# A change to a kernel

A Trainium2 kernel in raw Bass. Each change is traced through the code before it is run; then its result is given, and at the end why.

## The inputs

From the reference program:

~~~python
kernel_name = 'mk_flamingo_gated_d4_seqx_r8_c6f1cf'
~~~

The reference program's inputs, by name, type and shape:

~~~text
x: float32 [4, 256, 128]
ctx_1024: float32 [4, 256, 128]
mask_BxSxS2_bk0: bool [4, 256, 256]
g_xattn: float32 [4]
g_ffn: float32 [4]
L0_xattn_Wq: float32 [128, 128]
L0_xattn_Wk: float32 [128, 128]
L0_xattn_Wv: float32 [128, 128]
L0_xattn_Wo: float32 [128, 128]
L0_ffn_W_Q: float32 [128, 128]
L0_ffn_W_K: float32 [128, 128]
L0_ffn_W_O: float32 [128, 128]
L0_ffn_W_inv: float32 [128, 128]
L0_ffn_V_fwd: float32 [8, 128, 64]
L0_ffn_W_fwd: float32 [8, 128, 64]
L0_ffn_U_fwd: float32 [8, 128, 64]
L0_ffn_b_fwd: float32 [8, 128]
L0_ffn_V_inv: float32 [8, 128, 64]
L0_ffn_W_inv_exp: float32 [8, 128, 64]
L0_ffn_U_inv: float32 [8, 128, 64]
L0_ffn_b_inv: float32 [8, 128]
L0_ffn_router_w1: float32 [128, 128]
L0_ffn_router_b1: float32 [128]
L0_ffn_router_w2: float32 [8, 128]
L0_ffn_router_b2: float32 [8]
L0_ffn_alpha_bi: float32 []
L0_ffn_expert_bias: float32 [8]
L1_xattn_Wq: float32 [1024, 128]
L1_xattn_Wkv: float32 [2048, 128]
L1_xattn_Wo: float32 [128, 1024]
L1_xattn_nbias: float32 [1]
L1_ffn_centroids: float32 [8, 128]
L1_ffn_gamma: float32 [8, 128]
L1_ffn_beta: float32 [8, 128]
L1_ffn_W1: float32 [8, 512, 128]
L1_ffn_b1: float32 [8, 512]
L1_ffn_W2: float32 [8, 128, 512]
L1_ffn_b2: float32 [8, 128]
L2_ffn_kernel: float32 [128, 128]
L2_ffn_bias: float32 [128]
L2_ffn_a: float32 [128, 16]
L2_ffn_b: float32 [16, 128]
L3_xattn_ln_l_w: float32 [128]
L3_xattn_ln_l_b: float32 [128]
L3_xattn_ln_c_w: float32 [128]
L3_xattn_ln_c_b: float32 [128]
L3_xattn_Wq: float32 [128, 1024]
L3_xattn_Wkv: float32 [128, 2048]
L3_xattn_Wo: float32 [1024, 128]
L3_xattn_bo: float32 [128]
L3_ffn_gate_w: float32 [8, 128]
L3_ffn_gate_k: float32 [8, 128, 512]
L3_ffn_up_k: float32 [8, 128, 512]
L3_ffn_down_k: float32 [8, 512, 128]
L3_ffn_sh_gate: float32 [128, 256]
L3_ffn_sh_up: float32 [128, 256]
L3_ffn_sh_down: float32 [256, 128]
~~~

## The kernel

This version passes the check below. Parts that the changes do not touch are left out, as marked.

~~~python
from contextlib import ExitStack
import numpy as np
import concourse.bass as bass
from concourse import mybir
F32 = mybir.dt.float32
F32R = mybir.dt.float32r
U8 = mybir.dt.uint8
ALU = mybir.AluOpType
ACT = mybir.ActivationFunctionType
AX = mybir.AxisListType
P = 128
B, S, D = 4, 256, 128
T = B * S
NT = T // P
H = 16
HALF = 512
E = 8
BLK = 32
GH = P // BLK
NG = H // GH
DH8 = D // H
DH = 64
NQ = 4
# ... lines 24 to 26 left out
EPS = 1e-5
IEPS = 1e-32
CLIP = 11.0
ROUND = 12582912.0
SMALL = {}
# ... lines 32 to 43 left out
W_A = 2 * P
W_F0 = 4 * P
W_B = 4 * QW
W_F1 = 1024
W_F3 = 1536
W_SH = 768
NF = 4
class Order:
    def __init__(self, eng, sem):
        self.eng, self.sem = eng, sem
        self.base, self.i, self.per, self.local = 0, None, 0, 0
# ... lines 55 to 60 left out
    def done(self, ins):
        ins.then_inc(self.sem, 1)
        if self.i is None:
            self.base += 1
        else:
            self.local += 1
        return ins
    def wait(self):
        self.eng.wait_ge(self.sem, self.base if self.i is None else self.i * self.per + (self.base + self.local))
    def step(self, ins):
        self.done(ins)
        self.wait()
START = 4
class Signal:
    def __init__(self, sem, per, passes):
        self.sem, self.per, self.passes = sem, per, passes
    def at(self, call, i, k):
        return i * self.per + (call * self.per * self.passes + k + START)
def build(nc, x, ctx_tok, ctx_t, mask, small, wa0, wf0, wb1, wf1, wa2, wb3, wf3, out):
    stack = ExitStack()
    with stack:
        def sb(name, shape, dt=F32):
            return stack.enter_context(nc.sbuf_tensor(name, shape, dt))
        def sem(name):
            return stack.enter_context(nc.semaphore(name))
        sm = sb("small_operands", [P, N_SMALL])
        res = sb("residual", [P, NT, D])
        xn = sb("normed_tokens", [P, NT, D])
        xf = sb("normed_t", [P, T])
        xh = sb("normed_t_high", [P, T], F32R)
        xl = sb("normed_t_low", [P, T], F32R)
        out_t = sb("sublayer_out_t", [P, T])
        ctok = sb("context_tokens", [P, NT, D])
        ch = sb("context_t_high", [P, T], F32R)
        cl = sb("context_t_low", [P, T], F32R)
        gate = sb("tanh_gates", [P, 8])
        mask_u8 = sb("mask_bytes", [P, 2 * T], U8)
        w_floor_t = sb("score_floor", [P, 1])
        w_floor = w_floor_t[:, :]
        stats = sb("ln_stats", [P, NT, 6])
        mv = sb("ln_mean_var", [P, NT, 2])
        ve = sb("ln_var_eps", [P, NT])
        mhalf = sb("minus_half", [P, NT])
        rs = sb("ln_rstd", [P, NT])
        rt = sb("ln_newton", [P, NT])
        raw_a = sb("raw_a", [P, E * W_F1])
        raw_b = sb("raw_b", [P, E * W_F3 + W_SH])
        RA0, RF0 = 0, NG * W_A
        RB3 = 0
        RB1, RA2, CAP = 0, NQ * W_B, NQ * W_B + NG * W_A
        cap = raw_b[:, CAP:CAP + B * 2 * S].rearrange("p (b k q) -> p b k q", b=B, k=2)
        NWF, NWR = 8192, 9472
        wf = sb("work", [P, NWF])
        wr = sb("work_split", [P, NWR], F32R)
        def col(name, a=0, n=None):
            at, width = SMALL[name]
            return sm[:, at + a:at + (width if n is None else a + n)]
        ident = col("ident")
        ps = stack.enter_context(nc.psum_tensor("banks", [P, 8, HALF], F32))
        def bank(i, n=1):
            return ps[:, i, :] if n == 1 else ps[:, i:i + n, :].rearrange("p a b -> p (a b)")
        def half(t, h):
            return t[:, h * HALF:(h + 1) * HALF]
        def mm3(o, w, m, start=True, stop=True):
# ... lines 125 to 131 stand in the diff
        s_gate = sem("gates_ready")
        s_ctx = sem("context_split")
        s_ve = sem("ln_variance_ready")
        s_pow = sem("ln_power_ready")
        s_xn = sem("ln_tile_ready")
        s_xt = sem("ln_half_transposed")
        s_xf = sem("ln_half_copied")
        s_xs = sem("ln_half_split")
        s_rt = sem("out_half_back")
        s_vp = sem("values_tile_product")
        s_va = sem("values_ready")
        s_out = sem("stored")
        s_pcl, s_clear = sem("parts_cleared"), sem("feed_forward_cleared")
        s_res = sem("residual_done")
        s_ot, s_oc = sem("heads_transposed"), sem("heads_copied")
        def signals(prefix, passes, **per):
# ... lines 148 to 226 stand in the diff
        s_ainit = sem("a_cleared")
        a_y, a_yf, a_ky = wr[:, 0:1024], wr[:, 1024:2048], wr[:, 2048:3072]
# ... lines 229 to 238 left out
        a_att = wf[:, 7168:8192].rearrange("p (t d) -> p t d", t=NT)
        a_att_t = wf[:, 1024:2048]
# ... lines 241 to 248 left out
        def small_pe(pe, c, m):
            def at(i, name, k):
                pe.wait_ge(A[name].sem, A[name].at(c, i, k))
            def project(i, x, k):
                h = x % 2
                at(i, "w", 2 * (x // 2) + 2)
                if k:
                    at(i, "y", 2 * x + 1)
                src = (half(ch, h), half(cl, h)) if k else (half(xh, h), half(xl, h))
                mm3(bank(5), (a_wh[:, k * P:(k + 1) * P], a_wl[:, k * P:(k + 1) * P]), src).then_inc(A["q"].sem, 1)
# ... lines 259 to 296 left out
                last.then_inc(A["rt"].sem, 1)
# ... lines 298 to 346 left out
            def at(i, name, k):
                act.wait_ge(A[name].sem, A[name].at(c, i, k))
# ... lines 349 to 352 left out
                nc.scalar.activation(half(a_hi, k), bank(5), ACT.Copy).then_inc(A["hi"].sem, 1)
# ... lines 354 to 368 left out
                nc.scalar.activation(half(a_raw, x % 2), bank(4), ACT.Copy).then_inc(A["raw"].sem, 1)
# ... lines 370 to 386 left out
        def small_weights(dve, c, i, raw, r0, loaded=None):
            if loaded is not None:
                dve.wait_ge(loaded, 16)
            wqk = raw[:, bass.ds(i * W_A + r0, 2 * P)]
            nc.vector.tensor_copy(a_wh, wqk).then_inc(A["w"].sem, 1)
            dve.wait_ge(A["w"].sem, A["w"].at(c, i, 1))
            nc.vector.tensor_tensor(a_wl, wqk, a_wh.bitcast(F32), ALU.subtract).then_inc(A["w"].sem, 1)
        def small_dve(dve, order, c, raw, r0, before_last=None):
            def at(i, name, k):
                dve.wait_ge(A[name].sem, A[name].at(c, i, k))
# ... lines 397 to 432 left out
                    .then_inc(A["att"].sem, 1)
# ... lines 434 to 476 left out
            slot(NG - 1, 1, False, False, False)
        def small_out_pe(pe):
            pe.wait_ge(A["att"].sem, A["att"].at(0, NG, 0))
            for h in range(2):
# ... lines 481 to 488 stand in the diff
                nc.scalar.activation(half(a_att_t, h), bank(h), ACT.Copy).then_inc(s_oc, 1)
        class Count:
            def __init__(self, name, total):
                self.sem, self.total = sem("w_" + name), total
            def wait(self, eng, c, n):
                if n > 0:
                    eng.wait_ge(self.sem, c * self.total + n)
        NG8 = 8 * NQ
        LAST = NQ - 1
        W = {n: Count(n, t) for n, t in dict(
            w=2 * NQ, qk=NG8, eh=NG8, el=NG8, vp=4 * NQ, va=4 * NQ, s=NG8, y=NG8, p=NG8, ps=NG8, pv=NG8, pvc=4 * NQ,
            dn=4 * NQ, rec=LAST + 4, row=16 * LAST, rb=32 * LAST, sp=4, nm=4 * LAST, at=4, o=2 * NQ, acc=2 * NQ).items()}
# ... lines 501 to 522 left out
        def wide_pe(pe, c, m, raw, r0):
            def at(name, n):
                W[name].wait(pe, c, n)
            def project(x):
                i, p, h = x // 4, x // 2 % 2, x % 2
                at("w", 2 * i + 2)
                at("el", 2 * x)
                for n in range(2):
                    w = [t[:, n * QW + p * P:n * QW + (p + 1) * P] for t in w_w[i % 2]]
                    src = (half(ch, h), half(cl, h)) if n else (half(xh, h), half(xl, h))
                    mm3(bank(6 + n), w, src).then_inc(W["qk"].sem, 1)
# ... lines 534 to 578 left out
                last.then_inc(W["sp"].sem, 1)
# ... lines 580 to 591 left out
            def body(i):
# ... lines 593 to 617 left out
                if ahead:
# ... lines 619 to 622 left out
                    for h in range(2):
                        at("acc", 2 * (i - 1) + h + 1)
                        wide_values(i + 1, 2 + h, 6 + h)
                else:
# ... lines 627 to 635 stand in the diff
            scores(1)
            for i in range(NQ):
                body(i)
        def wide_act(act, c, func, bias):
            def at(name, n):
                W[name].wait(act, c, n)
            def high(x):
# ... lines 643 to 645 left out
                nc.scalar.activation(half(w_q[0], h), bank(6), ACT.Copy).then_inc(W["eh"].sem, 1)
                at("qk", 2 * x + 2)
                nc.scalar.activation(half(w_k[0], h), bank(7), ACT.Copy).then_inc(W["eh"].sem, 1)
# ... lines 649 to 687 left out
        def wide_pool(pool, c):
            def add(g):
# ... lines 690 to 693 left out
                                        v[:, :, 1, :], ALU.add).then_inc(W["ps"].sem, 1)
# ... lines 695 to 706 left out
        def wide_spread(sp, c):
            for i in range(LAST):
# ... lines 709 to 712 left out
                for h in range(2):
                    rows = w_rows[8 * h:8 * (h + 1), :].rearrange("r q -> (r q)").unsqueeze(0)
                    sp.dma_start(w_rb[c][DH * h:DH * (h + 1), :], rows.to_broadcast((DH, 8 * S))).then_inc(W["rb"].sem, 16)
        def wide_weights(dve, c, i, raw, r0, loaded=None):
            if loaded is not None:
                dve.wait_ge(loaded, 16)
            wide_weights_high(dve, c, i, raw, r0)
            wide_weights_low(dve, c, i, raw, r0)
        def wide_weights_high(dve, c, i, raw, r0):
            qkv = raw[:, i * W_B + r0:i * W_B + r0 + 3 * QW]
            W["qk"].wait(dve, c, 8 * (i - 1))
            nc.vector.tensor_copy(w_w[i % 2][0], qkv).then_inc(W["w"].sem, 1)
        def wide_weights_low(dve, c, i, raw, r0):
# ... lines 726 to 732 stand in the diff
                h = x % 2
                at("eh", 2 * x + 1)
                nc.vector.tensor_tensor(half(w_q[1], h), bank(6), half(w_q[0], h).bitcast(F32), ALU.subtract)\
# ... lines 736 to 739 left out
            def bound(g):
# ... lines 741 to 744 left out
                if c == 0:
                    ins = nc.vector.scalar_tensor_tensor(
                        out=v, in0=s, scalar=w_floor, op0=ALU.max, op1=ALU.min,
                        in1=cap[:, g % 4, :, :].rearrange("p k q -> p (k q)").unsqueeze(1).to_broadcast((P, 2, HALF)))
                else:
                    ins = nc.vector.tensor_scalar(v, s, -8.0 * CLIP, 8.0 * CLIP, ALU.max, ALU.min)
# ... lines 751 to 766 left out
                nc.vector.tensor_tensor(v, v, bank(5), ALU.mult).then_inc(W["at"].sem, 1)
            def add(i, h):
# ... lines 769 to 771 left out
                nc.vector.tensor_tensor(r, r, bank(6 + h), ALU.add).then_inc(W["acc"].sem, 1)
            def body(i):
                ahead = i < LAST
                for g in range(8):
# ... lines 776 to 790 left out
                    else:
                        if g % 2 == 0 and g:
                            normalise(g // 2 - 1)
                        if g == 4:
                            add(i - 1, 0)
                        if g == 6:
                            add(i - 1, 1)
                        if g % 2 == 1:
                            reciprocal(LAST + g // 2)
# ... lines 800 to 805 stand in the diff
            bound(0)
# ... lines 807 to 814 stand in the diff
                                                          op0=ALU.mult, op1=ALU.add))
            order.wait()
# ... lines 817 to 825 left out
        def split_stack(order, w, at, last=False):
            hi, lo = stk[:, :, at:at + E], stk[:, :, at + E:at + 2 * E]
            order.step(nc.vector.tensor_copy(hi.bitcast(F32R), w))
            ins = nc.vector.tensor_tensor(lo.bitcast(F32R), w, hi, ALU.subtract)
# ... lines 830 to 845 left out
        def softmax_dve(dve, order, n):
            order.step(nc.vector.tensor_reduce(mcol, lg, AX.X, ALU.max))
            nc.vector.tensor_tensor(lg, lg, mcol.unsqueeze(2).to_broadcast((P, NT, E)), ALU.subtract).then_inc(s_lx, 1)
            dve.wait_ge(s_le, n + 1)
            order.step(nc.vector.tensor_reduce(rcol, ex, AX.X, ALU.add))
            order.step(nc.vector.reciprocal(rcol, rcol))
            order.step(nc.vector.tensor_tensor(ex, ex, rcol.unsqueeze(2).to_broadcast((P, NT, E)), ALU.mult))
# ... lines 853 to 860 stand in the diff
            pe.wait_ge(s_st, n + 1)
            for t in range(NT):
                last = nc.tensor.transpose(ps[0:BLK, 6 + t // 4, (t % 4) * P:(t % 4 + 1) * P], stk[:, t, :], ident)
            last.then_inc(s_sk, 1)
        def stack_act(act, n, wt):
# ... lines 866 to 873 stand in the diff
        f_sel = [wr[:, 640 * b + 512:640 * b + 640] for b in range(4)]
        f_cum = wf[:, 0:1024]
# ... lines 876 to 912 left out
        def f0_pe(pe, m):
# ... lines 914 to 923 left out
            def at(i, name, k):
                pe.wait_ge(F[name].sem, F[name].at(0, i, k))
# ... lines 926 to 950 left out
            pe.wait_ge(s_xs, 2 * splits(m) + 2)
            pe.wait_ge(s_fc, 1)
# ... lines 953 to 958 left out
            f0_passes(pe, body)
# ... lines 960 to 967 stand in the diff
                nc.scalar.activation(f_h[br], bank(2 * br, 2), ACT.Gelu, bias=col("rb1")).then_inc(s_fh, 1)
            softmax_act(act, 0, src=lg2, dst=ex2)
            stack_act(act, 0, f_wt)
            for i in range(NKT):
                for n in range(4):
# ... lines 973 to 975 left out
                    nc.scalar.activation(f_xs[n % 2], bank(n % 2), ACT.Copy).then_inc(F["xs"].sem, 1)
            act.wait_ge(s_fb, 1)
            nc.scalar.activation(half(out_t, 0), bank(6), ACT.Copy).then_inc(s_fo, 1)
# ... lines 979 to 988 left out
        def f0_dve(dve, order):
# ... lines 990 to 996 left out
            def at(i, name, k):
                dve.wait_ge(F[name].sem, F[name].at(0, i, k))
# ... lines 999 to 1029 left out
            nc.vector.tensor_tensor(lg2, lg2, across(mcol2), ALU.subtract).then_inc(s_lx, 1)
# ... lines 1031 to 1035 left out
            hi, lo = [stk.rearrange("p t (b x e) -> p x b t e", b=2, x=2)[:, x] for x in range(2)]
            both = ex2.rearrange("p (b t) e -> p b t e", b=2)
            order.step(nc.vector.tensor_copy(hi.bitcast(F32R), both))
            nc.vector.tensor_tensor(lo.bitcast(F32R), both, hi, ALU.subtract).then_inc(s_st, 1)
            weigh(0, 0)
# ... lines 1041 to 1047 stand in the diff
        g_a = [(wr[:, 4096 + 1024 * k:4608 + 1024 * k], wr[:, 4608 + 1024 * k:5120 + 1024 * k]) for k in range(4)]
        g_wt = wr[:, 8192:9216]
# ... lines 1050 to 1055 left out
        PASSES = E // 2
# ... lines 1057 to 1060 left out
        def f1_shifts_pe(pe):
            pe.wait_ge(ld["f1"], 16)
            for e in range(E):
                for f in range(NF):
                    last = nc.tensor.matmul(ps[:, 4, e * NF + f:e * NF + f + 1],
                                            raw_a[:, e * W_F1 + f * P:e * W_F1 + (f + 1) * P], col("beta", e, 1),
# ... lines 1067 to 1074 stand in the diff
                    pe.wait_ge(G["w"].sem, G["w"].at(0, i, 5 * s + 5))
                pe.wait_ge(G["a"].sem, G["a"].at(0, i, max(0, n - 2)))
                mm3(ps[:, (0, 1, 2, 7)[n % 4], :], [v[:, f * P:(f + 1) * P] for v in g_w[s % 2]],
                    (half(xh, h), half(xl, h))).then_inc(G["up"].sem, 1)
            def body(i, last_pass):
                def at(name, k):
                    pe.wait_ge(G[name].sem, G[name].at(0, i, k))
# ... lines 1082 to 1089 left out
                for n in range(16):
                    if n + 2 < 16 or not last_pass:
                        up(i, n + 2)
                    if n % 8 == 2:
# ... lines 1094 to 1097 left out
                        last.then_inc(G["cb"].sem, 1)
                    down(n)
            pe.wait_ge(s_xs, 2 * splits(m) + 2)
            up(0, 0)
            up(0, 1)
# ... lines 1103 to 1110 stand in the diff
            def body(i, last_pass):
                def at(name, k):
                    act.wait_ge(G[name].sem, G[name].at(0, i, k))
                for n in range(16):
# ... lines 1115 to 1119 left out
                    nc.scalar.activation(g_af[n % 4], hidden, ACT.Relu, bias=b).then_inc(s_act, 1)
                    nc.scalar.activation(g_a[n % 4][0], hidden, ACT.Relu, bias=b).then_inc(G["a"].sem, 1)
# ... lines 1122 to 1131 left out
                    pool.wait_ge(G["acc"].sem, G["acc"].at(0, i, n - 1))
                    nc.gpsimd.tensor_tensor(half(out_t, h), half(out_t, h), g_t[h], ALU.add).then_inc(G["acc"].sem, 1)
            passes(pool, body)
        def f1_piece(dve, i, s, k):
# ... lines 1136 to 1140 left out
            if k == 0:
                ins = nc.vector.tensor_scalar(hi[:, 0:512], w1, gam, None, ALU.mult)
            elif k == 1:
                ins = nc.vector.tensor_copy(hi[:, 512:1024], w2)
            elif k == 2:
                dve.wait_ge(G["w"].sem, G["w"].at(0, i, 5 * s + 1))
                ins = nc.vector.scalar_tensor_tensor(out=lo[:, 0:512], in0=w1, scalar=gam,
                                                     in1=hi[:, 0:512].bitcast(F32), op0=ALU.mult, op1=ALU.subtract)
            elif k == 3:
                dve.wait_ge(G["w"].sem, G["w"].at(0, i, 5 * s + 2))
                ins = nc.vector.tensor_tensor(lo[:, 512:1024], w2, hi[:, 512:1024].bitcast(F32), ALU.subtract)
            else:
                nc.vector.tensor_tensor(g_b1[s], g_shift[:, bass.ds(i * (2 * NF) + s * NF, NF)], expert("b1", NF), ALU.add)
                ins = nc.vector.tensor_copy(g_sel[s], expert("sel_e", P))
            ins.then_inc(G["w"].sem, 1)
        def f1_first(dve):
            dve.wait_ge(ld["f1"], 16)
            for k in range(4):
                f1_piece(dve, 0, 0, k)
# ... lines 1160 to 1174 left out
            def step(i, n, last_pass=False):
                def at(name, k):
                    dve.wait_ge(G[name].sem, G[name].at(0, i, k))
                s = n // 8
                at("a", n + 1)
                at("dn", n - 3)
                nc.vector.tensor_tensor(g_a[n % 4][1], g_af[n % 4], g_a[n % 4][0].bitcast(F32), ALU.subtract)\
                    .then_inc(G["al"].sem, 1)
                if n % 4 == 1 and n > 1:
                    weigh(dve, i, (n - 5) // 4)
                for k in () if s == 1 and last_pass or n >= 16 else {2: (0, 1), 3: (2,), 4: (3, 4)}.get(n % 8, ()):
                    if k == 0:
                        at("dn", 8 * s)
                        at("cb", s)
                    if s == 0:
                        f1_piece(dve, i, 1, k)
                    else:
                        f1_piece(dve, i + 1, 0, k)
# ... lines 1193 to 1201 left out
                dve.wait_ge(G["acc"].sem, G["acc"].at(0, i, q - 1))
# ... lines 1203 to 1209 left out
        q_w = sb("quant_weights", [P, D])
# ... lines 1211 to 1218 left out
        def quant_dve(dve, order):
            dve.wait_ge(s_qa, 1)
            dve.wait_ge(s_ql, 1)
            scale, inv, w = q_s[2][:, :], q_s[3][:, :], q_w[:, :]
# ... lines 1223 to 1228 left out
            nc.vector.tensor_tensor(w, w, ps[:, 4, 0:D], ALU.add).then_inc(s_qw, 1)
        K = signals("f3", E // 2, w=10, gu=16, sg=16, a=16, ah=16, al=16, dn=16, cb=2, cc=2, t=4, acc=4)
# ... lines 1231 to 1237 left out
        k_cw = wf[:, 2048:3072]
        k_t = [wf[:, 3072 + 512 * k:3584 + 512 * k] for k in range(2)]
# ... lines 1240 to 1247 stand in the diff
                if h == 0 and f == 0:
                    if shared:
                        pe.wait_ge(s_kw, 2)
                    else:
                        pe.wait_ge(K["w"].sem, K["w"].at(0, i, 5 * (n // 8) + 5))
                pe.wait_ge(K["a"].sem, K["a"].at(0, i, n - 1))
# ... lines 1254 to 1256 left out
                last.then_inc(K["gu"].sem, 1)
            def body(i, last_pass, shared):
                steps = SHARED if shared else FULL
                def at(name, k):
                    pe.wait_ge(K[name].sem, K[name].at(0, i, k))
# ... lines 1262 to 1269 left out
                for n in range(len(steps)):
                    if n + 2 < len(steps) or not shared:
                        up(i, n + 2, shared or (last_pass and n + 2 >= 16))
                    if n % 8 == 3 and not shared:
# ... lines 1274 to 1277 left out
                        last.then_inc(K["cb"].sem, 1)
# ... lines 1279 to 1282 left out
            pe.wait_ge(s_wt, 3)
            with pe.Fori(0, PASSES - 1) as i:
# ... lines 1285 to 1292 stand in the diff
            def at(i, name, k):
                act.wait_ge(K[name].sem, K[name].at(0, i, k))
            def gates(i, n):
                at(i, "gu", n + 1)
                at(i, "a", n - 1)
                nc.scalar.activation(k_sg[n % 2], bank(n % 2), ACT.Silu).then_inc(K["sg"].sem, 1)
            def high(i, n):
                at(i, "a", n + 1)
                at(i, "dn", n - 1)
                nc.scalar.activation(k_a[n % 2][0], k_af[n % 2], ACT.Copy).then_inc(K["ah"].sem, 1)
# ... lines 1303 to 1320 left out
                    pool.wait_ge(K["acc"].sem, K["acc"].at(0, i, n - 1))
                    nc.gpsimd.tensor_tensor(half(out_t, h), half(out_t, h), k_t[h], ALU.add).then_inc(K["acc"].sem, 1)
# ... lines 1323 to 1325 left out
        def f3_piece(dve, i, s, k):
            w = raw_b[:, bass.ds(i * (2 * W_F3) + s * W_F3, W_F3)]
            hi, lo = k_w[s]
            c = slice(768 * (k % 2), 768 * (k % 2 + 1))
            if k < 2:
                ins = nc.vector.tensor_copy(hi[:, c], w[:, c])
            elif k < 4:
                dve.wait_ge(K["w"].sem, K["w"].at(0, i, 5 * s + k - 1))
                ins = nc.vector.tensor_tensor(lo[:, c], w[:, c], hi[:, c].bitcast(F32), ALU.subtract)
# ... lines 1335 to 1337 left out
        def f3_first(dve):
            dve.wait_ge(ld["f3"], 16)
            for k in range(5):
                f3_piece(dve, 0, 0, k)
        def f3_dve(dve, order):
# ... lines 1343 to 1354 left out
            def at(i, name, k):
                dve.wait_ge(K[name].sem, K[name].at(0, i, k))
# ... lines 1357 to 1371 left out
            def next_weights(i, s, k, last_pass):
# ... lines 1373 to 1379 left out
                elif k < 2:
# ... lines 1381 to 1384 left out
                    else:
                        dve.wait_ge(s_kw, 1)
                        ins = nc.vector.tensor_tensor(lo, w, hi.bitcast(F32), ALU.subtract)
                    ins.then_inc(s_kw, 1)
            def step(i, n, last_pass=False):
                at(i, "sg", n + 1)
                at(i, "al", n - 1)
                at(i, "ah", n - 1)
                nc.vector.tensor_tensor(k_af[n % 2], k_sg[n % 2], bank(2 + n % 2), ALU.mult).then_inc(K["a"].sem, 1)
                if n >= 1:
                    low(i, n - 1)
                if n % 4 == 2 and n > 2:
                    weigh(i, (n - 6) // 4)
                if n == 19:
                    weigh(i, 4)
                if n < 16:
                    for k in {3: (0, 1), 4: (2,), 5: (3, 4)}.get(n % 8, ()):
                        next_weights(i, n // 8, k, last_pass)
# ... lines 1403 to 1411 left out
        def split_ctx(dve, order):
            dve.wait_ge(ld["ctx_t"], 16)
            order.step(nc.vector.tensor_copy(ch[:, :], out_t[:, :]))
            nc.vector.tensor_tensor(cl[:, :], out_t[:, :], ch[:, :].bitcast(F32), ALU.subtract).then_inc(s_ctx, 1)
        def mask_cap(dve, order):
            dve.wait_ge(ld["mask"], 16)
# ... lines 1418 to 1425 left out
                    eng.sem_inc(use[name].sem, START)
        @block.sync
# ... lines 1428 to 1434 stand in the diff
            load(raw_a[:, RF0:RF0 + 2 * NKT * W_F0], wf0, "f0")
            load(mask_u8[:, :], mask, "mask")
            load(raw_b[:, RB1:RB1 + NQ * W_B], wb1, "b1")
            load(ctok[:, :, :], ctx_tok, "ctx_tok")
            load(raw_b[:, RA2:RA2 + NG * W_A], wa2, "a2")
            sp.wait_ge(A["w"].sem, A["w"].at(0, NG, 0))
            sp.wait_ge(F["u"].sem, F["u"].at(0, NKT, 0))
            load(raw_a[:, :], wf1, "f1")
            wide_spread(sp, 0)
            sp.wait_ge(G["w"].sem, G["w"].at(0, PASSES, 0))
            load(raw_a[:, RB3:RB3 + NQ * W_B], wb3, "b3")
            W["acc"].wait(sp, 0, 2 * NQ)
# ... lines 1447 to 1455 stand in the diff
            nc.gpsimd.memset(mhalf[:, :], -0.5).then_inc(s_init, 1)
            pool.wait_ge(s_init, 1)
# ... lines 1458 to 1478 left out
        def _(act):
            start(act, (A, "hi v p raw"), (F, "xs"), (G, "a cc"), (K, "sg ah cc"))
            act.wait_ge(ld["small"], 16)
            nc.scalar.activation(gate[:, :], col("gates"), ACT.Tanh).then_inc(s_gate, 1)
            norm_act(act, 0, f32=False, high=xh)
            act.wait_ge(s_vp, 1)
            nc.scalar.activation(a_vall, bank(0, 2), ACT.Copy).then_inc(s_va, 1)
            small_act(act, 0)
            small_out_act(act)
# ... lines 1488 to 1494 stand in the diff
            norm_act(act, 4, f32=False, high=xh)
# ... lines 1496 to 1502 stand in the diff
        @block.vector
        def _(dve):
            order = Order(dve, s_dve)
            start(dve, (A, "w y km red m2 yf att"), (F, "w z"), (G, "w al t"),
# ... lines 1507 to 1560 stand in the diff
            pe.wait_ge(ld["small"], 16)
            norm_pe(pe, 0, 0)
            pe.wait_ge(ld["ctx_t"], 16)
# ... lines 1564 to 1571 left out
            small_out_pe(pe)
            f0_compose_pe(pe)
# ... lines 1574 to 1580 stand in the diff
            f1_pe(pe, 3)
            norm_pe(pe, 4, 4)
# ... lines 1583 to 1594 stand in the diff
def tokens_first(a):
    return np.ascontiguousarray(a.reshape(NT, P, D).transpose(1, 0, 2))
def small_heads(wq, wk):
    a = np.zeros((P, NG, W_A), np.float32)
# ... lines 1599 to 1622 left out
        at, width = SMALL[name]
# ... lines 1624 to 1704 left out
        mask=np.ascontiguousarray(v["mask_BxSxS2_bk0"].reshape(B, S, 2, P).transpose(3, 0, 2, 1)).reshape(P, 2 * T),
        small=sm,
# ... lines 1707 to 1715 left out
~~~

## The check

Each version is built for the chip and then run in the instruction-level simulator with its race detector on. The run must end, and the outputs must be finite and agree with the reference within bounds. A version can fail by a data race, a semaphore race, a deadlock, NaN or inf, wrong values, a read of memory that it has not written, or a refusal by the build. The simulator fills memory that was never written with NaN and refuses most reads of bytes that still belong to an earlier tile. The race detector takes semaphore waits and drains, with what follows from them, as order. Queue order serves between TensorE's matmuls and transposes, except in the row-tile case below; on another engine it does not order a compute instruction's write after an earlier compute instruction's read, whatever the distance. It also counts as data races, when nothing orders them, two engines on one PSUM bank and 32-partition quadrant, reads included; two matmuls from different row tiles of one tiling mode into one bank and quadrant; and two Pool instructions in which different Q7 cores both read or both write the same 16 partitions, the cores being counted from each operand's start partition. A wait on an engine's compute instruction covers its earlier compute instructions. Most reads of SBUF or PSUM bytes last written under another tensor's name are refused, padding included.

## Change 1, to the kernel above

~~~diff
--- before.py
+++ after.py
@@ -125,7 +125,7 @@
             nc.tensor.matmul(o, w[0], m[0], start=start, stop=False)
             nc.tensor.matmul(o, w[0], m[1], start=False, stop=False)
             return nc.tensor.matmul(o, w[1], m[0], start=False, stop=stop)
-        ld = {n: sem("loaded_" + n) for n in ("x", "ctx_t", "ctx_tok", "small", "mask", "a0", "f0", "b1", "f1", "a2", "b3", "f3")}
+        ld = {n: sem("loaded_" + n) for n in ("x", "x1", "ctx_t", "ctx_tok", "small", "mask", "a0", "f0", "b1", "f1", "a2", "b3", "f3")}
         s_dve = sem("vector_own_steps")
         s_act = sem("scalar_own_steps")
         s_init = sem("constants_ready")
@@ -148,79 +148,91 @@
             return {k: Signal(sem(f"{prefix}_{k}"), n, passes) for k, n in per.items()}
         def splits(m):
             return m - (m > 6)
-        def norm_dve_tokens(dve, order, n, src, dst, meanwhile=None):
+        def norm_sums(dve, order, n, h, src):
+            tiles = range(4 * h, 4 * h + 4)
             if src is xn:
-                dve.wait_ge(s_xn, NT * n)
-            for t in range(NT):
+                dve.wait_ge(s_xn, NT * n - 4 + 4 * h)
+            for t in tiles:
                 order.done(nc.vector.bn_stats(stats[:, t, :], src[:, t, :]))
             order.wait()
-            for t in range(NT):
+            for t in tiles:
                 order.done(nc.vector.bn_aggr(mv[:, t, :], stats[:, t, :]))
             order.wait()
-            nc.vector.tensor_scalar(ve[:, :], mv[:, :, 1], EPS, None, ALU.add).then_inc(s_ve, 1)
-            dve.wait_ge(s_ve, n + 1)
+            at = slice(4 * h, 4 * h + 4)
+            nc.vector.tensor_scalar(ve[:, at], mv[:, at, 1], EPS, None, ALU.add).then_inc(s_ve, 1)
+        def norm_tiles(dve, order, n, h, src, dst):
+            at = slice(4 * h, 4 * h + 4)
+            dve.wait_ge(s_ve, 2 * n + h + 1)
+            dve.wait_ge(s_pow, 2 * n + h + 1)
+            order.step(nc.vector.tensor_tensor(rt[:, at], rs[:, at], rs[:, at], ALU.mult))
+            order.step(nc.vector.scalar_tensor_tensor(out=rt[:, at], in0=rt[:, at], scalar=-0.5, in1=ve[:, at],
+                                                      op0=ALU.mult, op1=ALU.mult))
+            order.step(nc.vector.scalar_tensor_tensor(out=rs[:, at], in0=rt[:, at], scalar=1.5, in1=rs[:, at],
+                                                      op0=ALU.add, op1=ALU.mult))
+            for t in range(4 * h, 4 * h + 4):
+                nc.vector.tensor_scalar(dst[:, t, :], src[:, t, :], mv[:, t, 0:1], rs[:, t:t + 1],
+                                        ALU.subtract, ALU.mult).then_inc(s_xn, 1)
+        def norm_dve_tokens(dve, order, n, src, dst, meanwhile=None, tail=None, first=0):
+            for h in range(first, 2):
+                if tail is not None:
+                    tail(h)
+                norm_sums(dve, order, n, h, src)
             if meanwhile is not None:
                 meanwhile()
-            dve.wait_ge(s_pow, n + 1)
-            order.step(nc.vector.tensor_tensor(rt[:, :], rs[:, :], rs[:, :], ALU.mult))
-            order.step(nc.vector.scalar_tensor_tensor(out=rt[:, :], in0=rt[:, :], scalar=-0.5, in1=ve[:, :],
-                                                      op0=ALU.mult, op1=ALU.mult))
-            order.step(nc.vector.scalar_tensor_tensor(out=rs[:, :], in0=rt[:, :], scalar=1.5, in1=rs[:, :],
-                                                      op0=ALU.add, op1=ALU.mult))
-            for t in range(NT):
-                nc.vector.tensor_scalar(dst[:, t, :], src[:, t, :], mv[:, t, 0:1], rs[:, t:t + 1],
-                                        ALU.subtract, ALU.mult).then_inc(s_xn, 1)
+            for h in range(2):
+                norm_tiles(dve, order, n, h, src, dst)
         def norm_pool(pool, n):
-            pool.wait_ge(s_ve, n + 1)
-            nc.gpsimd.tensor_tensor(rs[:, :], ve[:, :], mhalf[:, :], ALU.pow).then_inc(s_pow, 1)
-        def norm_pe(pe, n, m, src=xn):
+            for h in range(2):
+                at = slice(4 * h, 4 * h + 4)
+                pool.wait_ge(s_ve, 2 * n + h + 1)
+                nc.gpsimd.tensor_tensor(rs[:, at], ve[:, at], mhalf[:, at], ALU.pow).then_inc(s_pow, 1)
+        def norm_pe(pe, n, m, src=xn, k=6):
             for h in range(2):
                 for t in range(4 * h, 4 * h + 4):
                     pe.wait_ge(s_xn, NT * n + t + 1)
-                    last = nc.tensor.transpose(ps[:, 6 + h, (t % 4) * P:(t % 4 + 1) * P], src[:, t, :], ident)
+                    last = nc.tensor.transpose(ps[:, k + h, (t % 4) * P:(t % 4 + 1) * P], src[:, t, :], ident)
                 last.then_inc(s_xt, 1)
-        def norm_act(act, m, f32=True, high=None, w=None, b=None):
+        def norm_act(act, m, f32=True, high=None, w=None, b=None, k=6):
             for h in range(2):
                 act.wait_ge(s_xt, 2 * m + h + 1)
                 act.wait_ge(s_xs, 2 * splits(m))
                 if f32 and w is None:
-                    ins = nc.scalar.activation(half(xf, h), bank(6 + h), ACT.Copy)
+                    ins = nc.scalar.activation(half(xf, h), bank(k + h), ACT.Copy)
                 elif f32:
-                    ins = nc.scalar.activation(half(xf, h), bank(6 + h), ACT.Identity, bias=b, scale=w)
+                    ins = nc.scalar.activation(half(xf, h), bank(k + h), ACT.Identity, bias=b, scale=w)
                 if high is not None:
-                    ins = nc.scalar.activation(half(high, h), bank(6 + h), ACT.Copy)
+                    ins = nc.scalar.activation(half(high, h), bank(k + h), ACT.Copy)
                 ins.then_inc(s_xf, 1)
-        def norm_dve_split(dve, order, m, hi, lo, from_bank=True):
+        def norm_dve_split(dve, order, m, hi, lo, from_bank=True, k=6):
             for h in range(2):
                 dve.wait_ge(s_xf, 2 * m + h + 1)
-                src = bank(6 + h) if from_bank else half(xf, h)
+                src = bank(k + h) if from_bank else half(xf, h)
                 if not from_bank:
                     order.step(nc.vector.tensor_copy(half(hi, h), src))
                 nc.vector.tensor_tensor(half(lo, h), src, half(hi, h).bitcast(F32), ALU.subtract).then_inc(s_xs, 1)
-        def back_pe(pe):
+        def back_pe(pe, ready, k):
             for h in range(2):
+                pe.wait_ge(ready.sem, ready.at(0, E // 2, k + h - 1))
                 for t in range(4):
                     last = nc.tensor.transpose(ps[:, 6 + h, t * P:(t + 1) * P],
                                                out_t[:, (4 * h + t) * P:(4 * h + t + 1) * P], ident)
                 last.then_inc(s_rt, 1)
-        def tokens_pe(src, w):
+        def tokens_pe(pe, src, w, ready):
             for h in range(2):
+                pe.wait_ge(*ready[h])
                 for t in range(4):
                     last = nc.tensor.matmul(ps[:, 6 + h, t * P:(t + 1) * P],
                                             src[:, (4 * h + t) * P:(4 * h + t + 1) * P], w, start=True, stop=True)
                 last.then_inc(s_rt, 1)
-        def back_dve(dve, order, r, n, signal=None):
-            for h in range(2):
-                dve.wait_ge(s_rt, 2 * r + h + 1)
-                t = res[:, 4 * h:4 * h + 4, :].rearrange("p t d -> p (t d)")
-                ins = nc.vector.scalar_tensor_tensor(out=t, in0=bank(6 + h), scalar=gate[:, n:n + 1], in1=t,
-                                                     op0=ALU.mult, op1=ALU.add)
-                if signal is None:
-                    order.done(ins)
-                else:
-                    ins.then_inc(signal, 1)
+        def back_half(dve, order, r, n, h, signal=None):
+            dve.wait_ge(s_rt, 2 * r + h + 1)
+            t = res[:, 4 * h:4 * h + 4, :].rearrange("p t d -> p (t d)")
+            ins = nc.vector.scalar_tensor_tensor(out=t, in0=bank(6 + h), scalar=gate[:, n:n + 1], in1=t,
+                                                 op0=ALU.mult, op1=ALU.add)
             if signal is None:
-                order.wait()
+                order.step(ins)
+            else:
+                ins.then_inc(signal, 1)
         A = signals("a", NG, w=2, q=4, hi=4, y=4, km=8, v=2, mx=16, red=16, m2=2, mt=2, yf=2, s=8, p=8, pv=8,
                     raw=2, rt=2, att=2)
         s_acl = sem("a_tile_cleared")
@@ -481,8 +493,7 @@
                 for t in range(4 * h, 4 * h + 4):
                     last = nc.tensor.transpose(ps[:, h, (t % 4) * P:(t % 4 + 1) * P], a_att[:, t, :], ident)
                 last.then_inc(s_ot, 1)
-            pe.wait_ge(s_oc, 2)
-            tokens_pe(a_att_t, col("wo0"))
+            tokens_pe(pe, a_att_t, col("wo0"), ((s_oc, 1), (s_oc, 2)))
         def small_out_act(act):
             for h in range(2):
                 act.wait_ge(s_ot, h + 1)
@@ -627,9 +638,9 @@
                     output(i, 0)
                     spread(3)
                     output(i, 1)
-            pe.wait_ge(s_xs, 2 * splits(m) + 2)
-            project(0)
-            project(1)
+            for h in range(2):
+                pe.wait_ge(s_xs, 2 * splits(m) + h + 1)
+                project(h)
             at("va", 2)
             scores(0)
             at("va", 4)
@@ -726,7 +737,7 @@
             qkv = raw[:, i * W_B + r0:i * W_B + r0 + 3 * QW]
             W["w"].wait(dve, c, 2 * i + 1)
             nc.vector.tensor_tensor(w_w[i % 2][1], qkv, w_w[i % 2][0].bitcast(F32), ALU.subtract).then_inc(W["w"].sem, 1)
-        def wide_dve(dve, order, c, raw, r0):
+        def wide_dve(dve, order, c, raw, r0, between):
             def at(name, n):
                 W[name].wait(dve, c, n)
             def low(x):
@@ -800,6 +811,7 @@
                 if not ahead:
                     add(i, 0)
                     normalise(3)
+                    between()
                     add(i, 1)
             low(0)
             low(1)
@@ -807,8 +819,8 @@
             bound(1)
             for i in range(NQ):
                 body(i)
-        def tokens_in(dve, order, n, src):
-            for h in range(2):
+        def tokens_in(dve, order, n, src, halves=(0, 1)):
+            for h in halves:
                 r = res[:, 4 * h:4 * h + 4, :].rearrange("p t d -> p (t d)")
                 s = src[:, 4 * h:4 * h + 4, :].rearrange("p t d -> p (t d)")
                 order.done(nc.vector.scalar_tensor_tensor(out=r, in0=s, scalar=gate[:, n:n + 1], in1=r,
@@ -853,8 +865,10 @@
         def softmax_act(act, n, scale=1.0, src=lg, dst=ex):
             act.wait_ge(s_lx, n + 1)
             nc.scalar.activation(dst, src, ACT.Exp, scale=scale).then_inc(s_le, 1)
-        def logits_pe(src, w, k, at=0):
+        def logits_pe(src, w, k, at=0, ready=None):
             for t in range(NT):
+                if ready is not None and t % 4 == 0:
+                    nc.tensor.wait_ge(s_xf, ready + t // 4)
                 last = nc.tensor.matmul(ps[:, k, (at + t) * E:(at + t + 1) * E], src[:, t * P:(t + 1) * P], w, start=True, stop=True)
             last.then_inc(s_lg, 1)
         def stack_pe(pe, n):
@@ -866,8 +880,8 @@
             act.wait_ge(s_sk, n + 1)
             nc.scalar.activation(wt[0:BLK, :], ps[0:BLK, 6:8, :].rearrange("p a b -> p (a b)"), ACT.Copy).then_inc(s_wt, 1)
         F = signals("f0", NKT, w=6, x=4, yw=4, xs=4, z=4, u=4)
-        s_fm, s_fd, s_fp, s_fh, s_fc, s_fb, s_fo = [sem("f0_" + n) for n in (
-            "weights_product", "weights_copied", "router_product", "router_hidden", "sums_split", "bias", "whole")]
+        s_fm, s_fd, s_fp, s_fh, s_fc, s_fb, s_fo, s_fq = [sem("f0_" + n) for n in (
+            "weights_product", "weights_copied", "router_product", "router_hidden", "sums_split", "bias", "first_half", "second_half")]
         f_c = (wr[:, 4096:5120], wr[:, 5120:6144])
         f_wt = wr[:, 6144:7168]
         f_vw = [(wr[:, 640 * b:640 * b + 256], wr[:, 640 * b + 256:640 * b + 512]) for b in range(4)]
@@ -960,8 +974,7 @@
             for h in range(2):
                 nc.tensor.matmul(bank(6 + h), col("b_experts"), half(f_wt, h).bitcast(F32), start=False, stop=True)\
                     .then_inc(s_fb, 1)
-            pe.wait_ge(s_fo, 2)
-            tokens_pe(out_t, col("W_O"))
+            tokens_pe(pe, out_t, col("W_O"), ((s_fo, 1), (s_fq, 1)))
         def f0_act(act):
             for br in range(2):
                 act.wait_ge(s_fp, br + 1)
@@ -1041,7 +1054,7 @@
             weigh(0, 1)
             f0_passes(dve, body)
             dve.wait_ge(s_fb, 2)
-            nc.vector.tensor_copy(half(out_t, 1), bank(7)).then_inc(s_fo, 1)
+            nc.vector.tensor_copy(half(out_t, 1), bank(7)).then_inc(s_fq, 1)
         G = signals("f1", E // 2, w=10, up=16, a=16, al=16, dn=16, cb=2, cc=2, t=4, acc=4)
         s_gb = sem("f1_bias_product")
         g_w = [(wr[:, 2048 * s:2048 * s + 1024], wr[:, 2048 * s + 1024:2048 * s + 2048]) for s in range(2)]
@@ -1067,8 +1080,7 @@
                                             start=True, stop=True)
             last.then_inc(s_gb, 1)
         def f1_pe(pe, m):
-            pe.wait_ge(s_xf, 2 * m + 2)
-            logits_pe(xf, col("centroids"), 5)
+            logits_pe(xf, col("centroids"), 5, ready=2 * m + 1)
             def up(i, n):
                 s, h, f = n // 8, n // 4 % 2, n % 4
                 if n % 8 == 0:
@@ -1103,8 +1115,7 @@
             stack_pe(pe, 1)
             pe.wait_ge(s_wt, 2)
             passes(pe, body)
-            pe.wait_ge(G["acc"].sem, G["acc"].at(0, PASSES, 0))
-            back_pe(pe)
+            back_pe(pe, G["acc"], 0)
         def f1_act(act):
             softmax_act(act, 1, scale=-1.0)
             stack_act(act, 1, g_wt)
@@ -1240,8 +1251,7 @@
         FULL = [(s, h, f, NF) for s in range(2) for h in range(2) for f in range(NF)]
         SHARED = [(0, h, f, 2) for h in range(2) for f in range(2)]
         def f3_pe(pe, m):
-            pe.wait_ge(s_xf, 2 * m + 2)
-            logits_pe(xf, col("gate_w"), 5)
+            logits_pe(xf, col("gate_w"), 5, ready=2 * m + 1)
             pe.wait_ge(s_xs, 2 * splits(m) + 2)
             def up(i, n, shared=False):
                 s, h, f, nf = (SHARED if shared else FULL)[n % 16]
@@ -1285,8 +1295,7 @@
                 body(i, False, False)
             body(PASSES - 1, True, False)
             body(PASSES, True, True)
-            pe.wait_ge(K["acc"].sem, K["acc"].at(0, PASSES, 2))
-            back_pe(pe)
+            back_pe(pe, K["acc"], 2)
         def f3_act(act):
             softmax_act(act, 2)
             stack_act(act, 2, k_wt)
@@ -1428,7 +1437,8 @@
         def _(sp):
             def load(dst, src, name):
                 sp.dma_start(dst, src).then_inc(ld[name], 16)
-            load(res[:, :, :], x, "x")
+            load(res[:, 0:4, :], x[:, 0:4, :], "x")
+            load(res[:, 4:8, :], x[:, 4:8, :], "x1")
             load(sm[:, :], small, "small")
             load(out_t[:, :], ctx_t, "ctx_t")
             load(raw_a[:, RA0:RA0 + NG * W_A], wa0, "a0")
@@ -1447,9 +1457,10 @@
             sp.wait_ge(A["w"].sem, A["w"].at(1, NG, 0))
             load(raw_b[:, :], wf3, "f3")
             wide_spread(sp, 1)
-            sp.wait_ge(s_res, 2)
-            sp.dma_start(out, res[:, :, :]).then_inc(s_out, 16)
-            sp.wait_ge(s_out, 16)
+            for h in range(2):
+                sp.wait_ge(s_res, h + 1)
+                sp.dma_start(out[:, 4 * h:4 * h + 4, :], res[:, 4 * h:4 * h + 4, :]).then_inc(s_out, 16)
+            sp.wait_ge(s_out, 32)
         @block.gpsimd
         def _(pool):
             start(pool, (G, "acc"), (K, "acc"))
@@ -1488,7 +1499,7 @@
             f0_compose_act(act)
             norm_act(act, 1, high=xh)
             f0_act(act)
-            norm_act(act, 2, f32=False, high=xh)
+            norm_act(act, 2, f32=False, high=xh, k=4)
             wide_act(act, 0, ACT.Square, col("nbias"))
             norm_act(act, 3, high=xh)
             f1_act(act)
@@ -1496,7 +1507,7 @@
             small_act(act, 1)
             norm_act(act, 5, w=col("ln_c_w"), b=col("ln_c_b"))
             norm_act(act, 6)
-            norm_act(act, 7, w=col("ln_l_w"), b=col("ln_l_b"))
+            norm_act(act, 7, w=col("ln_l_w"), b=col("ln_l_b"), k=4)
             wide_act(act, 1, ACT.Exp, 0.0)
             norm_act(act, 8, high=xh)
             f3_act(act)
@@ -1507,54 +1518,71 @@
                   (K, "w a al t"))
             dve.wait_ge(ld["small"], 16)
             quant_dve_max(dve)
-            dve.wait_ge(ld["x"], 16)
-            norm_dve_tokens(dve, order, 0, res, xn, lambda: small_weights(dve, 0, 0, raw_a, RA0, ld["a0"]))
+            norm_dve_tokens(dve, order, 0, res, xn, lambda: small_weights(dve, 0, 0, raw_a, RA0, ld["a0"]),
+                            lambda h: dve.wait_ge(ld[("x", "x1")[h]], 16))
             norm_dve_split(dve, order, 0, xh, xl)
             split_ctx(dve, order)
             dve.wait_ge(s_gate, 1)
             small_dve(dve, order, 0, raw_a, RA0, lambda: (f0_scales(dve, order), mask_cap(dve, order)))
             quant_dve(dve, order)
-            back_dve(dve, order, 0, 0)
-            norm_dve_tokens(dve, order, 1, res, xn)
+            norm_dve_tokens(dve, order, 1, res, xn, None, lambda h: back_half(dve, order, 0, 0, h))
             norm_dve_split(dve, order, 1, xh, xl)
             f0_dve(dve, order)
-            back_dve(dve, order, 1, 1)
-            norm_dve_tokens(dve, order, 2, res, xn, lambda: wide_weights(dve, 0, 0, raw_b, RB1, ld["b1"]))
-            norm_dve_split(dve, order, 2, xh, xl)
+            norm_dve_tokens(dve, order, 2, res, xn, lambda: wide_weights(dve, 0, 0, raw_b, RB1, ld["b1"]),
+                            lambda h: back_half(dve, order, 1, 1, h))
+            norm_dve_split(dve, order, 2, xh, xl, k=4)
             order.step(nc.vector.memset(xn[:, :, :], 0.0))
-            wide_dve(dve, order, 0, raw_b, RB1)
-            W["acc"].wait(dve, 0, 2 * NQ)
-            tokens_in(dve, order, 2, xn)
-            norm_dve_tokens(dve, order, 3, res, xn, lambda: f1_first(dve))
+            def wide_half(c, n, h):
+                W["acc"].wait(dve, c, 2 * LAST + h + 1)
+                tokens_in(dve, order, n, xn, (h,))
+            def wide_first(c, n, k):
+                wide_half(c, n, 0)
+                norm_sums(dve, order, k, 0, res)
+            wide_dve(dve, order, 0, raw_b, RB1, lambda: wide_first(0, 2, 3))
+            norm_dve_tokens(dve, order, 3, res, xn, lambda: f1_first(dve), lambda h: wide_half(0, 2, h), 1)
             norm_dve_split(dve, order, 3, xh, xl)
             f1_shifts_dve(dve, order)
             f1_dve(dve, order)
             tokens_in(dve, order, 3, xn)
-            back_dve(dve, order, 2, 3)
-            norm_dve_tokens(dve, order, 4, res, xn, lambda: small_weights(dve, 1, 0, raw_b, RA2, ld["a2"]))
+            norm_dve_tokens(dve, order, 4, res, xn, lambda: small_weights(dve, 1, 0, raw_b, RA2, ld["a2"]),
+                            lambda h: back_half(dve, order, 2, 3, h))
             norm_dve_split(dve, order, 4, xh, xl)
-            small_dve(dve, order, 1, raw_b, RA2, lambda: norm_dve_tokens(dve, order, 5, ctok, ctok))
-            dve.wait_ge(A["att"].sem, A["att"].at(1, NG, 0))
-            tokens_in(dve, order, 4, a_att)
-            norm_dve_tokens(dve, order, 6, res, xn, lambda: norm_dve_split(dve, order, 5, ch, cl, False))
-            for h in range(2):
+            def context_and_first():
+                for h in range(2):
+                    norm_sums(dve, order, 5, h, ctok)
+                dve.wait_ge(A["att"].sem, A["att"].at(1, NG, -1))
+                tokens_in(dve, order, 4, a_att, (0,))
+                norm_sums(dve, order, 6, 0, res)
+                for h in range(2):
+                    norm_tiles(dve, order, 5, h, ctok, ctok)
+            def last_att(h):
+                dve.wait_ge(A["att"].sem, A["att"].at(1, NG, 0))
+                tokens_in(dve, order, 4, a_att, (h,))
+            small_dve(dve, order, 1, raw_b, RA2, context_and_first)
+            norm_dve_tokens(dve, order, 6, res, xn, lambda: norm_dve_split(dve, order, 5, ch, cl, False), last_att, 1)
+            def quantised(h):
                 dve.wait_ge(s_rt, 2 * 3 + h + 1)
                 r = xn[:, 4 * h:4 * h + 4, :]
-                order.done(nc.vector.tensor_tensor(r, bank(6 + h).rearrange("p (t d) -> p t d", t=4),
+                order.step(nc.vector.tensor_tensor(r, bank(6 + h).rearrange("p (t d) -> p t d", t=4),
                                                    col("quant_bias").unsqueeze(1).to_broadcast((P, 4, D)), ALU.add))
-            order.wait()
-            tokens_in(dve, order, 5, xn)
-            norm_dve_tokens(dve, order, 7, res, xn, lambda: wide_weights(dve, 1, 0, raw_a, RB3, ld["b3"]))
-            norm_dve_tokens(dve, order, 8, xn, xn)
+                tokens_in(dve, order, 5, xn, (h,))
+            for h in range(2):
+                quantised(h)
+                norm_sums(dve, order, 7, h, res)
+            wide_weights(dve, 1, 0, raw_a, RB3, ld["b3"])
+            for h in range(2):
+                norm_tiles(dve, order, 7, h, res, xn)
+                norm_sums(dve, order, 8, h, xn)
+            for h in range(2):
+                norm_tiles(dve, order, 8, h, xn, xn)
             norm_dve_split(dve, order, 7, xh, xl, False)
             order.step(nc.vector.tensor_copy(xn[:, :, :], col("bo").unsqueeze(1).to_broadcast((P, NT, D))))
-            wide_dve(dve, order, 1, raw_a, RB3)
-            W["acc"].wait(dve, 1, 2 * NQ)
-            tokens_in(dve, order, 6, xn)
-            norm_dve_tokens(dve, order, 9, res, xn, lambda: f3_first(dve))
+            wide_dve(dve, order, 1, raw_a, RB3, lambda: wide_first(1, 6, 9))
+            norm_dve_tokens(dve, order, 9, res, xn, lambda: f3_first(dve), lambda h: wide_half(1, 6, h), 1)
             norm_dve_split(dve, order, 8, xh, xl)
             f3_dve(dve, order)
-            back_dve(dve, order, 4, 7, s_res)
+            for h in range(2):
+                back_half(dve, order, 4, 7, h, s_res)
         @block.tensor
         def _(pe):
             start(pe, (A, "q mx mt s pv rt"), (F, "x yw u"), (G, "up dn cb"), (K, "gu dn cb"))
@@ -1574,7 +1602,7 @@
             norm_pe(pe, 1, 1)
             f0_pe(pe, 1)
             wide_first_values_pe(pe, 0)
-            norm_pe(pe, 2, 2)
+            norm_pe(pe, 2, 2, k=4)
             wide_pe(pe, 0, 2, raw_b, RB1)
             f1_shifts_pe(pe)
             norm_pe(pe, 3, 3)
@@ -1583,12 +1611,11 @@
             small_pe(pe, 1, 4)
             norm_pe(pe, 5, 5, ctok)
             norm_pe(pe, 6, 6)
-            pe.wait_ge(s_xf, 2 * 6 + 2)
             pe.wait_ge(s_qw, 1)
-            tokens_pe(xf, q_w[:, :])
+            tokens_pe(pe, xf, q_w[:, :], ((s_xf, 2 * 6 + 1), (s_xf, 2 * 6 + 2)))
             pe.wait_ge(s_xs, 2 * splits(5) + 2)
             wide_first_values_pe(pe, 1)
-            norm_pe(pe, 8, 7)
+            norm_pe(pe, 8, 7, k=4)
             wide_pe(pe, 1, 7, raw_a, RB3)
             norm_pe(pe, 9, 8)
             f3_pe(pe, 8)
~~~

### Trace

1. The diff in order.
- `ld` gains "x1".
- LayerNorm splits into `norm_sums` and `norm_tiles`, four tiles a half. `s_ve` and `s_pow` now count 2 per norm, and `stats`, `mv`, `ve`, `rs`, `rt` are used by slices.
- `norm_pe`, `norm_act` and `norm_dve_split` take a bank base `k`.
- `back_pe` and `tokens_pe` wait per half, on banks 6 and 7. `back_dve` becomes `back_half`.
- Small output waits `s_oc` at 1, then 2.
- `wide_pe` projects per half. `wide_dve` gains `between`. `tokens_in` gains `halves`, and `logits_pe` gains `ready`.
- `s_fo` is split into `s_fo` and `s_fq`.
- f1 and f3 take the new `back_pe`.
- The load of x and the store of `res` go in halves.
- Norms 2 and 8 use banks 4 and 5.
- The DVE program interleaves norms 1 to 7 and 9 with residual updates, and norm 8 with norm 7's tiles.
- PE waits for `tokens_pe` of the quantised part move.

2. Loads and store. `res[:, 0:4, :]` signals "x" and `res[:, 4:8, :]` signals "x1", each on its own semaphore. The tail `dve.wait_ge(ld[("x", "x1")[h]], 16)` precedes each half's sums. At the end, `s_res` 1 and 2 gate the two stores and `s_out` is waited for only at its full 32, so no partial count of two DMAs is used. This closes.

3. Counting of the ordinary norm. For n = 0, sums h=0 raise `s_ve` to 1 and h=1 to 2. Pool waits 1, then 2, and raises `s_pow` likewise. `norm_tiles` waits `2*n + h + 1`, which is 1 and 2. For n = 9 the values are 19 and 20. With ten norms the total is 20, matching two increments per norm. The moved wait on `s_ve` also orders DVE's own read of `mv` and `ve`.

4. Feed-forward tail `back_pe(pe, G["acc"], 0)`. `at(0, 4, -1)` is 16 - 1 + 4 = 19, and the h=1 wait is 20. Pool's adds alternate halves, so 19 covers the last add to half 0 if `h` follows n as the add lines suggest. Could bank 6 still be read by DVE for half 1? The banks of `down` are left out, so that stays open and carries no weight. For f3, K counts 1 and 2 of the shared pass have the same form.

5. Semaphore split in f0. ScalarE raises `s_fo` for half 0 from bank 6, and VectorE raises `s_fq` for half 1 from bank 7. `tokens_pe` waits (s_fo, 1) before it writes bank 6 and (s_fq, 1) before bank 7. Each semaphore has one producer, so no wait is met by the wrong increment.

6. Banks 4 and 5 for norms 2 and 8. `project(0)` writes banks 6 and 7 after half 0 only, so keeping the norm in 6 and 7 would clash with half 1's readers. Moving to 4 and 5 avoids that. Are earlier users of 4 and 5 finished? The product in bank 4 that `quant_dve` adds is read by the instruction that raises `s_qw`, which PE waits for before norm 8. The banks of `wide_first_values_pe` are left out. The `va` waits before `scores(0)` and `scores(1)` suggest that the value banks are the score banks.

7. Wide tail. With LAST = 3, `wide_half(c, n, 0)` waits acc at 2*3 + 1 = 7, just raised by `add(3, 0)`. It updates `res` tiles 0 to 3 from `xn` half 0, and `tokens_in` ends in `order.wait()`. `norm_sums(3, 0)` then raises `s_ve` to 7. After `add(i, 1)`, the norm resumes with first=1: acc 8, `s_ve` 8. Nothing between uses `mv` or `ve`. This closes.

8. Norms 7 and 8. Sums 7 h=0,1 bring `s_ve` to 15, 16. Then `norm_tiles(7, 0)` waits `s_pow` 15 and writes `xn` tiles 0 to 3, taking `s_xn` to 60. `norm_sums(8, 0, xn)` waits `s_xn` at 64 - 4 + 0 = 60, which its writers have reached. Its overwrite of `mv[:, 0:4]` and `ve[:, 0:4]` follows completed tiles 7 h=0 and Pool's read (pow 15). `norm_tiles(7, 1)` touches columns 4 to 7 only. This interleaving is ordered.

9. Norms 5 and 6, `context_and_first`. Does the same care hold there? Its order is:
- `norm_sums(..., 5, 0, ctok)` and `norm_sums(..., 5, 1, ctok)`: write `stats`, `mv`, `ve` for all eight tiles, `s_ve` to 11 and 12.
- wait on att: at(1, 4, -1) = 8 + 8 - 1 + 4 = 19; `tokens_in(dve, order, 4, a_att, (0,))`.
- `norm_sums(dve, order, 6, 0, res)`: writes `stats[:, 0:4]`, `mv[:, 0:4]`, `ve[:, 0:4]`, `s_ve` to 13.
- only then `norm_tiles(dve, order, 5, h, ctok, ctok)`.

There is one `mv`, one `ve`, one `rs`, declared `[P, NT, 2]`, `[P, NT]`, `[P, NT]`, with no index by norm.

10. Pool side of step 9. For n = 5, h = 0, after `s_ve` 11, Pool reads `ve[:, 0:4]` and writes `rs[:, 0:4]`, raising `s_pow` to 11. DVE's `tensor_scalar(ve[:, at], ...)` of norm 6 h=0 has no wait on `s_pow`. The printed att and `order` waits concern DVE's own work, and the first `s_pow` wait is in `norm_tiles(5, 0)`, afterwards. Pool's read of `ve[:, 0:4]` and DVE's write of it are therefore unordered.

11. A second pair is in the same place. After 13, Pool's norm 6 instruction writes `rs[:, 0:4]` again. DVE's `norm_tiles(5, 0)` waits `s_pow` 11 only, then reads and rewrites `rs[:, 0:4]` and uses `rs[:, t:t + 1]` as scalars for four tiles. `norm_pool(6)` waits on `s_ve` 13, already given; any `s_xn` wait would not be in it. The two engines share those bytes with no ordering wait. The Trainium skill's overview states that engines run in parallel and are ordered only through semaphores.

12. Values in the same place. Even with lucky timing, `norm_tiles(5, 0)` takes `mv[:, t, 0:1]` for t = 0 to 3, and these now hold means of `res`. The context tiles would be normalised by the wrong mean: finite and wrong. The race is on the way there and the detector meets it during the run. Whether count 19 of att is issued before `before_last` lies in left-out lines. Count 19 is the first half of the last group and the last slot is half 1, so a hang is not shown.

13. Weighing. The unordered `ve` and `rs` accesses between VectorE and Pool around norms 5 and 6 are certain from printed lines. The clobbered means would be a later consequence in the output comparison. The bank questions of steps 4 and 6 are only possible. The forecast is a data race.

Verdict before the run: it fails with a data race (chance of passing: 4 in 100).

### Result

The version failed with a data race.

~~~text
RaceCondition: Single-core race (core 0)
WRITE(ln_var_eps) without proper synchronization with prior op READ(ln_var_eps) which is Pool instruction #92, but this WRITE is only synchronized with Pool instructions through #91.
Prior Instruction I-330 :  PL TensorTensor wait:S[ln_variance_ready]>=11 out=[dt.float32@ln_rstd_set:[[8, 128], [1, 4]]] in=[dt.float32@ln_var_eps_set:[[8, 128], [1, 4]], dt.float32@minus_half_set:[[8, 128], [1, 4]]] op=AluOpType.pow  update:S[ln_power_ready]++1
Current Instruction I-3768 : DVE TensorScalarPtr wait:S[vector_own_steps]>=236 out=[dt.float32@ln_var_eps_set:[[8, 128], [1, 4]]] in=[dt.float32@ln_mean_var_set+1:[[16, 128], [2, 4]], 0.00001] op0=AluOpType.add reverse0=False op1=AluOpType.bypass reverse1=False apply_transpose=False is_tensor_scalar_addr=False is_scalar_tensor_tensor=False is_tensor_tensor_scan=False negate_second_output=False  update:S[ln_variance_ready]++1
~~~

## Trying a fix

Steps 9 to 12 found it: Pool #92, I-330, is norm 5's `pow` reading `ln_var_eps` columns 0 to 3 at `ln_variance_ready` 11; I-3768 is norm 6's write of them, synchronized only through Pool #91. Norm 5's tiles, with their `s_pow` waits, must precede norm 6's sums.

~~~diff
--- before.py
+++ after.py
@@ -1553,7 +1553,7 @@
                 dve.wait_ge(A["att"].sem, A["att"].at(1, NG, -1))
                 tokens_in(dve, order, 4, a_att, (0,))
-                norm_sums(dve, order, 6, 0, res)
                 for h in range(2):
                     norm_tiles(dve, order, 5, h, ctok, ctok)
+                norm_sums(dve, order, 6, 0, res)
             def last_att(h):
                 dve.wait_ge(A["att"].sem, A["att"].at(1, NG, 0))
~~~

The `s_pow` waits at 11 and 12 now precede norm 6's write of `ve`. The `order.wait()` after `bn_stats` covers the tiles' reads of `mv`, and Pool's next write of `rs` waits for `s_ve` 13, raised after those tiles. No count changes, and the failing run had already passed the att wait. Left-out banks in the second wide call and f3 remain a risk, but they mirror phases already run. Chance of passing: 89 in 100.

The patched version passed the check.

The run confirms the reordering in the simulator; the patched version was not run on a chip. This cures the fault: norm 5's tiles use `mv`, `ve` and `rs` before norm 6 overwrites them. It gives up having norm 6's first sums under way while Pool computes norm 5's powers. The cause's "must precede norm 6's sums" holds only while both norms share these buffers; separate buffers would also serve. It is also stricter than needed: norm 6's first sums write columns 0 to 3 only, so they need to follow only norm 5's half-0 tiles, as steps 7 and 8 of the norms are interleaved in `norm_tiles(dve, order, 7, h, res, xn)` and `norm_sums(dve, order, 8, h, xn)`.

## Why change 1 failed

The rule, from the message, is that a write must be ordered after another engine's earlier read of the same bytes, here by a wait. The Trainium skill's overview likewise says engines synchronize only through semaphores. Before the change, norm 5's `dve.wait_ge(s_pow, n + 1)` and its tiles preceded norm 6's sums.

A chip would be harmed: by DVE's program order `mv[:, 0:4]` holds norm 6's means when the context tiles read it, whatever Pool's timing. That result was not run.

The trace in hindsight. The forecast was right, by the reported cause. Step 10 decided it: it names Pool's read of `ve[:, 0:4]` and DVE's later write with no `s_pow` wait between. Recounting gives `s_ve` 11 for norm 5, 13 for norm 6 and 19 for `A["att"].at(1, NG, -1)`, as written. The second pair on `rs` (step 11) and the overwritten means (step 12) are not in the message; the patched version has neither, since norm 5's tiles finish with the buffers first. Step 13 goes too far in calling the `rs` pair certain from printed lines: the Pool program's calls of `norm_pool` stand in left-out lines, so what Pool waits for between norms 5 and 6 is not shown. Steps 4 and 6 rested on left-out bank use; the patched version keeps those lines, so the check settles them in the simulator only. Step 12 left the att count's timing open; the failing run had already passed that wait when it reported the write.

To carry over. When writes to shared buffers are moved ahead of work that still uses them, as norm 6's sums were moved ahead of norm 5's tiles, list every such buffer and find what orders its last use on each engine, Pool included, before the new write.
